# A change to a kernel

A Trainium2 kernel in raw Bass. Each change is traced through the code before it is run; then its result is given, and at the end why.

## The inputs

The reference program's inputs, by name, type and shape:

~~~text
x: float32 [3125, 64]
src: int32 [53125]
dst: int32 [53125]
edge_attr_16: float32 [53125, 16]
L0_gnn_W1: float32 [64, 64]
L0_gnn_b1: float32 [64]
L0_gnn_W2: float32 [64, 64]
L0_gnn_b2: float32 [64]
L0_gnn_gamma: float32 [64]
L0_gnn_beta: float32 [64]
L1_gnn_W1: float32 [64, 256]
L1_gnn_b1: float32 [256]
L1_gnn_W2: float32 [256, 256]
L1_gnn_b2: float32 [256]
L1_gnn_W3: float32 [256, 64]
L1_gnn_b3: float32 [64]
L2_gnn_enc_W: float32 [64, 64]
L2_gnn_enc_b: float32 [64]
L2_gnn_msg_W1: float32 [3, 144, 64]
L2_gnn_msg_b1: float32 [3, 64]
L2_gnn_msg_W2: float32 [3, 64, 64]
L2_gnn_msg_b2: float32 [3, 64]
L2_gnn_gru_Wih: float32 [3, 64, 192]
L2_gnn_gru_Whh: float32 [3, 64, 192]
L2_gnn_gru_bih: float32 [3, 192]
L2_gnn_gru_bhh: float32 [3, 192]
L2_gnn_ro_W1: float32 [64, 64]
L2_gnn_ro_b1: float32 [64]
L2_gnn_ro_W2: float32 [64, 64]
L2_gnn_ro_b2: float32 [64]
L3_gnn_W1: float32 [64, 64]
L3_gnn_a_src1: float32 [64]
L3_gnn_a_dst1: float32 [64]
L3_gnn_b1: float32 [64]
L3_gnn_W2: float32 [64, 64]
L3_gnn_a_src2: float32 [64]
L3_gnn_a_dst2: float32 [64]
L3_gnn_b2: float32 [64]
~~~

## The kernel

This version passes the check below. Parts that the changes do not touch are left out, as marked.

~~~python
from contextlib import ExitStack
import concourse.bass as bass
from concourse import mybir
F32 = mybir.dt.float32
I32 = mybir.dt.int32
I16 = mybir.dt.int16
BF16 = mybir.dt.bfloat16
ALU = mybir.AluOpType
ACT = mybir.ActivationFunctionType
AX = mybir.AxisListType
P = 128
N, E, D = 3125, 53125, 64
NT = -(-N // P)
NP = NT * P
COLS, GROUPS = 8, 4
SPAN = COLS * GROUPS
L = -(-E // P)
L = -(-L // SPAN) * SPAN
EP = P * L
NG = L // COLS
TRIPS = L // SPAN
# ... lines 22 to 27 stand in the diff
NC = -(-NP // CH)
BN_EPS = LN_EPS = 1e-5
SLOPE = 0.2
BIG = 1e30
NLAYER = 3
# ... lines 33 to 35 left out
NORM = [("std", "A"), ("norm", "V")]
PHASES = {
# ... lines 38 to 55 stand in the diff
    names = [name for name, _ in PHASES[phase]]
    return [(names[k], step - k) for step in range(NC + len(names) - 1) for k in reversed(range(len(names)))
# ... lines 58 to 68 left out
    def __init__(self, k, hot, width=D, fed=(0, 0, 0, 0), lent=(0, 0, 0, 0)):
        self.k, self.hot, self.width, self.u, self.fed, self.lent = k, hot, width, sum(hot), fed, lent
# ... lines 71 to 105 left out
EBANK = 6
# ... lines 107 to 111 left out
def slot_of(k, g):
    return (k * NG + g) % RING
def stores_before(k, g):
    return (k * NG + g) // RING
def tiles(c):
    return range(c * CH // P, min(NT, (c + 1) * CH // P))
def cols(c):
    return slice(c * CH, min(NP, (c + 1) * CH))
class Chain:
    def __init__(self, eng, sem):
        self.eng, self.sem, self.n = eng, sem, 0
    def link(self, ins):
        ins.then_inc(self.sem, 1)
        self.n += 1
        self.eng.wait_ge(self.sem, self.n)
# ... lines 127 to 130 left out
def build(nc, a, out):
    with ExitStack() as ctx:
        ctx.enter_context(nc.allow_non_contiguous_dma(reason="a few columns of one value per partition"))
        def sb(name, shape, dt=F32):
            return ctx.enter_context(nc.sbuf_tensor(name, shape, dt))
        def sem(name):
            return ctx.enter_context(nc.semaphore(name))
        def dram(name, shape, dt=F32):
# ... lines 139 to 152 left out
        FM = [big[:, PLACE[k] * NP:(PLACE[k] + 1) * NP] for k in range(8)]
        spans = sb("spans", [P, NP])
# ... lines 155 to 160 left out
        xN = sb("xN", [P, NT, D])
        nodes = sb("nodes", [P, NT * (W + WG)])
        yN = nodes[:, 0:NT * W].rearrange("p (t d) -> p t d", t=NT)
        gN = nodes[:, NT * W:].rearrange("p (t d) -> p t d", t=NT)
        ringG = sb("ringG", [P, RING, COLS * WG])
# ... lines 166 to 176 left out
        ident = sb("ident", [P, P])
# ... lines 178 to 184 left out
        has = sb("has", [P, NT])
# ... lines 186 to 192 stand in the diff
        end_i = sb("end_i", [P, NT], I32)
# ... lines 194 to 199 left out
        below = sb("below", [P, 2])
# ... lines 201 to 208 stand in the diff
        tails = sb("tails", [P, W + 2])
# ... lines 210 to 212 left out
        last_row = sb("last_row", [1, P])
# ... lines 214 to 227 stand in the diff
        w_e_parts = sb("w_e_parts", [P, 3, NLAYER * D], BF16)
        w_e_mix = sb("w_e_mix", [P, NLAYER * D], BF16)
        node_minus = sb("node_minus", [P, NT])
        b_pq = sb("b_pq", [P, NLAYER, 2 * D])
        w_m2 = sb("w_m2", [W, NLAYER, D])
        w_rz = sb("w_rz", [P, NLAYER, P])
# ... lines 234 to 242 stand in the diff
        def hot_of(way):
# ... lines 244 to 269 left out
        ps = ctx.enter_context(nc.psum_tensor("ps", [P, 8, 512], F32))
# ... lines 271 to 279 left out
        filled, done_a, done_v = sem("filled"), sem("done_a"), sem("done_v")
# ... lines 281 to 293 left out
        edge_product, edge_added = sem("edge_product"), sem("edge_added")
# ... lines 295 to 297 left out
        sums_in = [sem(f"sums_in{c}") for c in range(NC)]
# ... lines 299 to 302 left out
        maxima_ready, maxima_turned = sem("maxima_ready"), sem("maxima_turned")
# ... lines 304 to 309 stand in the diff
            return (done_a if WHO[name] == "A" else done_v), DONE_AT[name, c]
        src_d, dst_d, x_d, ef_d = a["src"], a["dst"], a["x"], a["edge_attr_16"]
# ... lines 312 to 317 stand in the diff
            return x[:, tiles(c).start:tiles(c).stop, 0:width]
        def rows_of(k, g):
            return ringG[:, slot_of(k, g), 0:COLS * PASSES[k].width]
# ... lines 321 to 326 stand in the diff
# ... lines 327 to 332 left out
        weight_loads = [
            (w01[:], a["L0_gnn_W1"]), (w02[:], a["L0_gnn_W2"]),
            (c0[:, 0:1], a["L0_gnn_b1"].unsqueeze(1)), (c0[:, 1:2], a["L0_gnn_b2"].unsqueeze(1)),
            (c0[:, 2:3], a["L0_gnn_gamma"].unsqueeze(1)), (c0[:, 3:4], a["L0_gnn_beta"].unsqueeze(1)),
            (w11[:], a["L1_gnn_W1"]), (w12[:], a["L1_gnn_W2"].rearrange("(k p) n -> p k n", p=P)),
# ... lines 338 to 344 stand in the diff
            (w_m2[0:D], a["L2_gnn_msg_W2"].rearrange("l k n -> k l n")),
# ... lines 346 to 349 left out
# ... lines 350 to 357 stand in the diff
            weight_loads.append((w_e[n * EF:(n + 1) * EF].rearrange("k (l n) -> k l n", l=NLAYER),
                                 a["L2_gnn_msg_W1"][:, 2 * D:, :].rearrange("l k n -> k l n")))
# ... lines 360 to 368 stand in the diff
        block = ctx.enter_context(nc.Block())
        @block.sync
        def _(sp):
# ... lines 372 to 492 left out
            for l in range(NLAYER):
# ... lines 494 to 496 left out
                for c in range(NC):
# ... lines 498 to 503 stand in the diff
# ... lines 504 to 508 left out
            for l in range(2):
                next_sources(5 + l)
                for c in range(NC):
                    sp.wait_ge(*done(f"gh{l}", c))
                    sp.dma_start(chunk_of(tab[5 + l], c), chunk(gN, c, WG)).then_inc(table_out, 16)
                    sp.dma_start(chunk_of(adtab[l], c), chunk(adN, c, 2)).then_inc(adtab_out, 16)
# ... lines 515 to 518 left out
                for i in range(TRIPS):
# ... lines 520 to 526 stand in the diff
                                 yN[:, t.start:t.stop, 0:D]).then_inc(out_done, 16)
            sp.dma_start(out[full * P:N], yN[0:N - full * P, full, 0:D]).then_inc(out_done, 16)
            sp.wait_ge(out_done, 16 * (-(-full * P // CH) + 1))
# ... lines 530 to 598 left out
        def _(act):
# ... lines 600 to 671 left out
            def drain(out_ap, in_ap, fn, bias=0.0):
                return nc.scalar.activation(out_ap, in_ap, fn, bias=bias)
            def run_wave(phase, work):
                for name, c in wave(phase):
                    if WHO[name] == "A":
                        if is_filled(name):
                            act.wait_ge(*FILL(name, c))
                        work[name](c, cols(c)).then_inc(done_a, 1)
            def bank(c, lo=0, hi=D):
                n = cols(c)
# ... lines 682 to 693 stand in the diff
                nc.scalar.copy(hot_stage_h[n][:], hot_stage[n][:]).then_inc(hot_src_made, 1)
# ... lines 695 to 701 left out
            act.dma_start(sums_w[EP:EP + 1, :], zeros[0:1, 0:WG]).then_inc(zeros_out, 16)
            act_pass(0)
# ... lines 704 to 715 stand in the diff
                                                           scale=bn[:, 5:6]),
                "l0_std": std("l0_back")})
            act_pass(1)
            run_wave("gin1", {
                "l1_T": turn_to(FM[0]),
                "l1_w1a": lambda c, n: drain(FM[1][:, n], bank(c, 0, P), ACT.Relu, c1[:, 0:1]),
# ... lines 722 to 731 stand in the diff
                    drain(FM[4][D:P, n], bank(c), ACT.Sigmoid, b_z[0:D, l, 0:1])
                    return drain(FM[3][D:P, n], bank(c, D, P), ACT.Sigmoid, b_r[D:P, l, 0:1])
                def new_value(c, n, l=l):
                    act.wait_ge(*done(f"cell{l}", c))
                    return drain(FM[5][D:P, n], FM[5][D:P, n], ACT.Tanh, b_n[D:P, l, 0:1])
# ... lines 737 to 754 stand in the diff
            link = chain.link
            def wide(value, width=D):
                return value.unsqueeze(2).to_broadcast([P, value.shape[1], width])
            def leaky(out_ap, in_ap):
                return v.scalar_tensor_tensor(out_ap, in_ap, SLOPE, in_ap, ALU.mult, ALU.max)
            def banked(c, width=D):
                return ps[:, c, :].rearrange("p (t d) -> p t d", d=P)[:, 0:len(tiles(c)), 0:width]
            def run_wave(phase, work):
                for name, c in wave(phase):
                    if WHO[name] == "V":
                        work[name](c).then_inc(done_v, 1)
                        v.wait_ge(*done(name, c))
# ... lines 767 to 775 left out
            def start_piece(k, i, q):
# ... lines 777 to 781 left out
# ... lines 782 to 787 stand in the diff
                    v.wait_ge(bank_done, BANKS_BEFORE[k] + i * way.banks)
            def make_tile(k, i, q, x):
                way, m = PASSES[k], k * TRIPS + i
                if x < len(way.mine(q)):
                    t = way.mine(q)[x]
                    ins = v.tensor_scalar(hot_of(way)[t], src_hot[m % 2][:, 0:way.u * P], node_f[:, t:t + 1], None,
# ... lines 794 to 892 left out
            def attend_trip(l, i):
# ... lines 894 to 896 left out
                for j in range(GROUPS):
# ... lines 898 to 915 left out
                    for u in range(COLS):
# ... lines 917 to 921 left out
                        ins = v.scalar_tensor_tensor(rows[:, u, 1:WG], before, expo[:, g % 2, 0, u:u + 1],
# ... lines 923 to 926 left out
                        else:
# ... lines 928 to 943 stand in the diff
                    v.wait_ge(*done(prefix + "_std", c))
                    r = rstd[:, t.start:t.stop]
                    link(v.reciprocal(r, r))
                    return v.tensor_tensor(chunk(dst, c), chunk(yN, c), wide(r), ALU.mult)
                return go
            def back(name):
# ... lines 950 to 956 stand in the diff
                    v.wait_ge(sums_in[c], 16 * len(tiles(c)) * (k + 1))
                    v.wait_ge(*FILL(name, c))
                    link(v.tensor_tensor(chunk(yN, c), chunk(gN, c), banked(c), ALU.add))
                    return extra(c)
                return go
            def add_x(c):
                return v.tensor_tensor(chunk(yN, c), chunk(yN, c), chunk(xN, c), ALU.add)
            def message_table(l):
                def go(c):
                    v.wait_ge(*FILL(f"pq{l}", c))
                    return v.tensor_tensor(chunk(pq, c, P), banked(c, P), b_pq[:, l, :].unsqueeze(1).to_broadcast(
                        [P, len(tiles(c)), P]), ALU.add)
                return go
# ... lines 970 to 975 left out
# ... lines 976 to 981 stand in the diff
# ... lines 982 to 1027 left out
            v.tensor_scalar(last_row[:], pen_row[:, 1:P + 1], -1.0, None, ALU.is_lt).then_inc(lasts_ready, 1)
# ... lines 1029 to 1034 stand in the diff
            link(v.tensor_tensor(w_e[:], w_e[:], w_e_parts[:, 0], ALU.subtract))
            link(v.tensor_copy(w_e_parts[:, 1], w_e[:]))
            v.tensor_tensor(w_e_parts[:, 2], w_e[:], w_e_parts[:, 1], ALU.subtract).then_inc(w_e_split, 1)
# ... lines 1038 to 1050 left out
            link(v.tensor_scalar(FM[1], FM[1], tail[:, 0:1], None, ALU.is_le))
# ... lines 1052 to 1078 stand in the diff
            link(v.tensor_tensor(bn[:, 6:7], bn[:, 0:1], bn[:, 5:6], ALU.mult))
            v.tensor_tensor(bn[:, 7:8], c0[:, 3:4], bn[:, 6:7], ALU.subtract).then_inc(bn_scale_ready, 1)
# ... lines 1081 to 1084 left out
            for i in range(TRIPS):
                pooled_trip(1, i)
                if i < 8:
# ... lines 1088 to 1094 left out
                    v.tensor_tensor(ef_parts[:, 2], raw, ef_parts[:, 1], ALU.subtract).then_inc(ef_split, 1)
# ... lines 1096 to 1116 stand in the diff
                v.wait_ge(q_row_in, 16 * (l + 1))
                v.wait_ge(q_in[0], 16 * (l * (NG // QRING) + 1))
                for u in range(COLS):
                    link(running(2 + l, 0, u, ringQ[:, 0, :], q_row[:, l, :]))
# ... lines 1121 to 1129 stand in the diff
                    n = cols(c)
# ... lines 1131 to 1134 left out
                def state(c, l=l):
                    v.wait_ge(*done(f"tanh{l}", c))
                    n = cols(c)
                    h, x = STATE[:, n], FM[5][D:P, n]
# ... lines 1139 to 1150 stand in the diff
                v.wait_ge(ad_row_in, 16 * (l + 1))
                link(v.tensor_tensor_scan(ad_e[:, :, 0], same[:], ad_e[:, :, 0], ad_row[:, l, 0:1], ALU.mult, ALU.add))
                make_unit(k, 1)
# ... lines 1154 to 1161 stand in the diff
                v.tensor_tensor_scan(car_row[:, 1, ::-1], pen_row[:, 1:P + 1][:, ::-1], car_row[:, 0, ::-1], -BIG,
# ... lines 1163 to 1167 left out
                v.wait_ge(tail_scale, l + 1)
# ... lines 1169 to 1209 stand in the diff
            def run_wave(phase, work):
                names = [name for name, _ in PHASES[phase]]
                for name, c in wave(phase):
                    if is_filled(name):
                        k = names.index(name)
                        if k:
                            pe.wait_ge(*done(names[k - 1], c))
                        work[name](c).then_inc(filled, 1)
            def carries(tails, width=D):
                def go(c):
                    for j, t in enumerate(tiles(c)):
                        mm = pe.matmul(ps[:, c, j * P:j * P + width], spans[:, t * P:(t + 1) * P], tails,
                                       start=True, stop=True)
                    return mm
                return go
            def turn(source, width=D):
                def go(c):
                    for j, t in enumerate(tiles(c)):
# ... lines 1228 to 1239 stand in the diff
                    for q, (wt, x) in enumerate(pairs):
                        mm = pe.matmul(ps[0:rows, c, 0:n.stop - n.start], wt, x[:, n], start=(q == 0),
                                       stop=(q == len(pairs) - 1))
                    return mm
                return go
            def node_product(x, wt, width):
                def go(c):
                    for j, t in enumerate(tiles(c)):
                        mm = pe.matmul(ps[:, c, j * P:j * P + width], x[:, t * P:(t + 1) * P], wt, start=True,
                                       stop=True)
                    return mm
                return go
# ... lines 1252 to 1322 left out
            pe.transpose(ps[0:1, 7, 0:P], flag[:, 4:5], ident[:]).then_inc(pens_turned, 1)
            pe.wait_ge(lasts_ready, 1)
            pe.transpose(ps[:, 7, 0:1], last_row[:], ones[0:1, :]).then_inc(lasts_turned, 1)
# ... lines 1326 to 1335 stand in the diff
                fetch_unit(1, trip_of(i))
            pe.wait_ge(summed, 2 * NG)
            run_wave("gin1", {
                "l1_carry": carries(last_row_of(1)), "l1_T": turn(yN),
# ... lines 1340 to 1360 stand in the diff
            for l in range(2):
# ... lines 1362 to 1367 left out
                pe.transpose(ps[0:1, 7, 0:P], running_max[:, L:L + 1], ident[:]).then_inc(maxima_turned, 1)
# ... lines 1369 to 1376 stand in the diff
# ... lines 1377 to 1397 left out
~~~

## The check

Each version is built for the chip and then run in the instruction-level simulator with its race detector on. The run must end, and the outputs must be finite and agree with the reference within bounds. A version can fail by a data race, a semaphore race, a deadlock, NaN or inf, wrong values, a read of memory that it has not written, or a refusal by the build. The simulator fills memory that was never written with NaN and refuses most reads of bytes that still belong to an earlier tile. The race detector takes semaphore waits and drains, with what follows from them, as order. Queue order serves between TensorE's matmuls and transposes, except in the row-tile case below; on another engine it does not order a compute instruction's write after an earlier compute instruction's read, whatever the distance. It also counts as data races, when nothing orders them, two engines on one PSUM bank and 32-partition quadrant, reads included; two matmuls from different row tiles of one tiling mode into one bank and quadrant; and two Pool instructions in which different Q7 cores both read or both write the same 16 partitions, the cores being counted from each operand's start partition. A wait on an engine's compute instruction covers its earlier compute instructions. Most reads of SBUF or PSUM bytes last written under another tensor's name are refused, padding included.

## Change 1, to the kernel above

~~~diff
--- before.py
+++ after.py
@@ -22,6 +22,7 @@
 RING, QRING, ERING = 8, 4, 4
 W = D + 1
 WG = D + 2
+WX = D + 3
 HID = 256
 EF = 16
 CH = 512
@@ -38,18 +39,18 @@
     "gin0": [("l0_carry", "V"), ("l0_T", "A"), ("l0_w1", "A"), ("l0_w2", "A"), ("l0_stats", "V")],
     "gin0_end": [("l0_bn", "A"), ("l0_back", "V")] + [("l0_" + n, w) for n, w in NORM],
     "gin1": [("l1_carry", "V"), ("l1_T", "A"), ("l1_w1a", "A"), ("l1_w1b", "A"), ("l1_w2a", "A"), ("l1_w2b", "A"),
-             ("l1_w3", "A"), ("l1_back", "V")] + [("l1_" + n, w) for n, w in NORM]
-            + [("l2_T", "A"), ("enc", "A"), ("pq0", "V")],
+             ("l1_back", "V")] + [("l1_" + n, w) for n, w in NORM] + [("l2_T", "A"), ("pq0", "V")],
+    "enc": [("enc", "A")],
 }
 for _l in range(NLAYER):
-    PHASES[f"gru{_l}"] = [(f"carry{_l}", "V"), (f"T{_l}", "A"), (f"agg{_l}", "A"), (f"rz{_l}", "A"),
+    PHASES[f"gru{_l}"] = [(f"T{_l}", "A"), (f"agg{_l}", "A"), (f"rz{_l}", "A"),
                           (f"cell{_l}", "V"), (f"tanh{_l}", "A"), (f"state{_l}", "V")]
     PHASES[f"gru{_l}"] += ([(f"pq{_l + 1}", "V")] if _l < NLAYER - 1 else
-                           [("ro1", "A"), ("ro2", "A"), ("l2_back", "V")] + [("l2_" + n, w) for n, w in NORM]
-                           + [("gT0", "A"), ("gh0", "V")])
-PHASES["gat0"] = [("gmax0", "V"), ("gexp0", "A"), ("gmix0", "V"), ("gT1", "A"), ("gh1", "V")]
-PHASES["gat1"] = [("gmax1", "V"), ("gexp1", "A"), ("gmix1", "V")] + [("l3_" + n, w) for n, w in NORM]
-UNFILLED = ("std", "norm", "tanh", "state", "gmix", "gexp", "stats", "bn")
+                           [("ro1", "A"), ("l2_back", "V")] + [("l2_" + n, w) for n, w in NORM]
+                           + [("gT0", "A"), ("gh0", "A")])
+PHASES["gat0"] = [("gtop0", "V"), ("gexp0", "A"), ("gmix0", "V"), ("gT1", "A"), ("gh1", "A")]
+PHASES["gat1"] = [("gtop1", "V"), ("gexp1", "A"), ("gmix1", "V")]
+UNFILLED = ("std", "norm", "tanh", "state", "gtop", "gmix", "gexp", "stats", "bn")
 def is_filled(name):
     return not any(u in name for u in UNFILLED)
 def wave(phase):
@@ -186,7 +187,6 @@
         no_edge = sb("no_edge", [P, NT])
         deg = sb("deg", [P, NT])
         tmp = sb("tmp", [P, NT])
-        tmp2 = sb("tmp2", [P, NT])
         top = sb("top", [P, NT])
         gap3 = sb("gap3", [P, NT, 3])
         start_i = sb("start_i", [P, NT], I32)
@@ -201,8 +201,10 @@
         flag = sb("flag", [P, 6])
         stat = sb("stat", [P, NT])
         rstd = sb("rstd", [P, NT])
+        eps = sb("eps", [P, 1])
         adN = sb("adN", [P, NT, 2])
-        self_s = sb("self_s", [P, NT])
+        three = sb("three", [P, NT, 3])
+        top_beside = sb("top_beside", [P, NT])
         pair = sb("pair", [P, 2, 2, COLS])
         expo = sb("expo", [P, 2, 2, COLS])
         alpha = sb("alpha", [P, COLS])
@@ -214,14 +216,17 @@
         val_row = sb("val_row", [1, P])
         car_row = sb("car_row", [1, 2, P])
         bn = sb("bn", [D, 8])
-        bn_chunk = sb("bn_chunk", [D, 4, NC])
+        bn_chunk = sb("bn_chunk", [D, NC, 6])
         w01, w02 = sb("w01", [D, D]), sb("w02", [D, D])
         c0 = sb("c0", [D, 4])
         w11 = sb("w11", [D, HID])
         w12 = sb("w12", [P, 2, HID])
         w13 = sb("w13", [P, 2, D])
         c1 = sb("c1", [P, 4])
-        c13 = sb("c13", [D, 1])
+        b13 = sb("b13", [1, 4, D])
+        ones_row = sb("ones_row", [1, P])
+        centre = sb("centre", [D, D])
+        off_mean = sb("off_mean", [P, 4])
         enc_w, enc_b = sb("enc_w", [D, P]), sb("enc_b", [P, 1])
         w_pq = sb("w_pq", [P, NLAYER, 2 * D])
         w_e = sb("w_e", [P, NLAYER * D])
@@ -234,9 +239,12 @@
         w_n = sb("w_n", [P, NLAYER, P])
         b_z, b_r = sb("b_z", [P, NLAYER, 2]), sb("b_r", [P, NLAYER, 2])
         b_n = sb("b_n", [P, NLAYER, 2])
-        ro1, ro2, c_ro = sb("ro1", [P, D]), sb("ro2", [D, D]), sb("c_ro", [D, 2])
+        ro1, ro2, c_ro = sb("ro1", [P, W]), sb("ro2", [W, D]), sb("c_ro", [W, 1])
+        ew_pq = sb("ew_pq", [D, 2 * D])
         gw = sb("gw", [D, 2, D])
-        g_src, g_dst, g_b = sb("g_src", [P, 2, D]), sb("g_dst", [P, 2, D]), sb("g_b", [P, 2, D])
+        gwx = sb("gwx", [D, 2, WX])
+        g_a = sb("g_a", [D, 2, 3])
+        g_b0, g_b1 = sb("g_b0", [D, 1]), sb("g_b1", [P, D])
         def split_of(way):
             return FM[7].bitcast(BF16)[:, 0:NT * 3 * way.width].rearrange("p (t j) -> p t j", t=NT)
         beyond = big[:, 6 * NP:8 * NP]
@@ -304,6 +312,9 @@
         carries_ready, carries_turned = sem("carries_ready"), sem("carries_turned")
         tail_gap, tail_scale, tails_ready = sem("tail_gap"), sem("tail_scale"), sem("tails_ready")
         bn_scale_ready, bn_done = sem("bn_scale_ready"), sem("bn_done")
+        spread_ready, spread_done = sem("spread_ready"), sem("spread_done")
+        prep_filled, prep_drained = sem("prep_filled"), sem("prep_drained")
+        deg_ready, carried, node_weighted, normed = sem("deg_ready"), sem("carried"), sem("node_weighted"), sem("normed")
         out_done = sem("out_done")
         OPEN = 8
         def done(name, c):
@@ -312,6 +323,9 @@
         FILL = lambda name, c: (filled, FILLED_AT[name, c])
         STATE = FM[1][D:P]
         pq = FM[6].rearrange("p (t d) -> p t d", t=NT)
+        turned = FM[2][:, 0:3 * D]
+        enc_wide = FM[2][:, 3 * D:3 * D + P]
+        before_part = FM[7][:, 0:NT * W].rearrange("p (t d) -> p t d", d=W)
         def chunk_of(table, c):
             return table.rearrange("(t p) d -> p t d", p=P)[:, tiles(c).start:tiles(c).stop]
         def chunk(x, c, width=D):
@@ -321,6 +335,8 @@
         def last_row_of(k):
             w = PASSES[k].width
             return rows_of(k, NG - 1)[:, (COLS - 1) * w:]
+        def last_row_wide(k):
+            return ringG[:, slot_of(k, NG - 1), (COLS - 1) * D:COLS * D + 1]
         ef_raw_d = ef_d.rearrange("f (h x) -> (f h) x", h=8)
         def ef_mix_d(k):
             return ef_mix[k * EF:(k + 1) * EF].rearrange("f (h x) -> (f h) x", h=8)
@@ -338,7 +354,6 @@
             (w13[:], a["L1_gnn_W3"].rearrange("(k p) n -> p k n", p=P)),
             (c1[:, 0:1], a["L1_gnn_b1"][0:P].unsqueeze(1)), (c1[:, 1:2], a["L1_gnn_b1"][P:HID].unsqueeze(1)),
             (c1[:, 2:3], a["L1_gnn_b2"][0:P].unsqueeze(1)), (c1[:, 3:4], a["L1_gnn_b2"][P:HID].unsqueeze(1)),
-            (c13[:], a["L1_gnn_b3"].unsqueeze(1)),
             (enc_w[:, D:P], a["L2_gnn_enc_W"]), (enc_b[D:P], a["L2_gnn_enc_b"].unsqueeze(1)),
             (w_pq[D:P, :, 0:D], a["L2_gnn_msg_W1"][:, 0:D, :].rearrange("l k n -> k l n")),
             (w_pq[D:P, :, D:2 * D], a["L2_gnn_msg_W1"][:, D:2 * D, :].rearrange("l k n -> k l n")),
@@ -350,8 +365,9 @@
             (b_r[D:P, :, 0], bih[:, :, 0]), (b_r[D:P, :, 1], bhh[:, :, 0]),
             (b_z[0:D, :, 0], bih[:, :, 1]), (b_z[0:D, :, 1], bhh[:, :, 1]),
             (b_n[D:P, :, 0], bih[:, :, 2]), (b_n[D:P, :, 1], bhh[:, :, 2]),
-            (ro1[D:P], a["L2_gnn_ro_W1"]), (ro2[:], a["L2_gnn_ro_W2"]),
-            (c_ro[:, 0:1], a["L2_gnn_ro_b1"].unsqueeze(1)), (c_ro[:, 1:2], a["L2_gnn_ro_b2"].unsqueeze(1)),
+            (ro1[D:P, 0:D], a["L2_gnn_ro_W1"]), (ro2[0:D], a["L2_gnn_ro_W2"]),
+            (c_ro[0:D, 0:1], a["L2_gnn_ro_b1"].unsqueeze(1)), (ro2[D:W], a["L2_gnn_ro_b2"].unsqueeze(0)),
+            (g_b0[:], a["L3_gnn_b1"].unsqueeze(1)), (g_b1[:], a["L3_gnn_b2"].partition_broadcast(P)),
             (b_pq[:, :, D:2 * D], a["L2_gnn_msg_b1"].partition_broadcast(P)),
         ]
         for n in range(len(COMBOS)):
@@ -360,9 +376,11 @@
         for l in range(2):
             weight_loads += [
                 (gw[:, l, :], a[f"L3_gnn_W{l + 1}"]),
-                (g_src[:, l, :], a[f"L3_gnn_a_src{l + 1}"].partition_broadcast(P)),
-                (g_dst[:, l, :], a[f"L3_gnn_a_dst{l + 1}"].partition_broadcast(P)),
-                (g_b[:, l, :], a[f"L3_gnn_b{l + 1}"].partition_broadcast(P))]
+                (g_a[:, l, 0:1], a[f"L3_gnn_a_src{l + 1}"].unsqueeze(1)),
+                (g_a[:, l, 1:2], a[f"L3_gnn_a_dst{l + 1}"].unsqueeze(1)),
+                (g_a[:, l, 2:3], a[f"L3_gnn_a_src{l + 1}"].unsqueeze(1))]
+        for j in range(4):
+            weight_loads.append((b13[:, j, :], a["L1_gnn_b3"].unsqueeze(0)))
         def lent_by(m):
             return len(TILES) * sum(any(PASSES[n // TRIPS].lent) for n in range(m + 1)) if any(
                 PASSES[m // TRIPS].lent) else 0
@@ -498,6 +516,8 @@
                     sp.wait_ge(*done(f"pq{l}", c))
                     sp.dma_start(chunk_of(tab[2 + l], c), chunk(pq, c)).then_inc(table_out, 16)
                     sp.dma_start(chunk_of(qtab[l], c), chunk(pq, c, 2 * D)[:, :, D:]).then_inc(qtable_out, 16)
+                if l == 0:
+                    sp.wait_ge(*FILL("enc", NC - 1))
                 feed_unit(2 + l, 0)
                 sp.wait_ge(q_scattered, 16 * NT * (l + 1))
                 sp.wait_ge(split_ready, 3 + l)
@@ -520,7 +540,7 @@
                     trip(5 + l, i)
             full = N // P
             for c in range(NC):
-                sp.wait_ge(*done("l3_norm", c))
+                sp.wait_ge(normed, c + 1)
                 t = range(tiles(c).start, min(tiles(c).stop, full))
                 if len(t):
                     sp.dma_start(out[t.start * P:t.stop * P].rearrange("(t p) d -> p t d", p=P),
@@ -682,12 +702,20 @@
                 return ps[lo:hi, c, 0:n.stop - n.start]
             def turn_to(array, rows=D):
                 return lambda c, n: drain(array[0:rows, n], bank(c, 0, rows), ACT.Copy)
+            def deviation(out_ap, squares):
+                return nc.scalar.activation(out_ap, squares, ACT.Sqrt, bias=eps[:], scale=1.0 / D)
             def std(prev):
                 def go(c, n):
                     act.wait_ge(*done(prev, c))
                     t = tiles(c)
-                    return drain(rstd[:, t.start:t.stop], stat[:, t.start:t.stop], ACT.Sqrt)
+                    return deviation(rstd[:, t.start:t.stop], stat[:, t.start:t.stop])
                 return go
+            def turned_banks(c, lo, hi):
+                return ps[:, c, :].rearrange("p (t d) -> p t d", d=P)[:, 0:len(tiles(c)), lo:hi]
+            def attention_table(c, n):
+                nc.scalar.copy(chunk(gN, c, W), turned_banks(c, 0, W))
+                nc.scalar.copy(chunk(adN, c, 2), turned_banks(c, W, WX))
+                return nc.scalar.copy(chunk(yN, c), turned_banks(c, 1, W))
             act.sem_inc(evicted, OPEN)
             for n in range(len(HOT_SETS)):
                 act.wait_ge(hot_src_in, 16 * len(HOT_SETS))
@@ -704,12 +732,22 @@
             act.wait_ge(weights_in, 16 * len(weight_loads))
             for q in range(len(TILES)):
                 act.wait_ge(hot_kept[q], 16 * TRIPS)
+            act.wait_ge(prep_filled, 1)
+            nc.scalar.copy(turned[:, 0:D], ps[:, 7, 0:D]).then_inc(prep_drained, 1)
+            nc.scalar.copy(turned[0:D, D:3 * D], ps[0:D, 7, D:3 * D]).then_inc(prep_drained, 1)
+            nc.scalar.activation(enc_wide[D:P], ident[D:P, :], ACT.Identity, bias=enc_b[D:P], scale=0.0
+                                 ).then_inc(prep_drained, 1)
+            act.wait_ge(prep_filled, 2)
+            nc.scalar.copy(ew_pq[:], ps[0:D, 7, 3 * D:3 * D + P]).then_inc(prep_drained, 1)
+            for l in range(2):
+                nc.scalar.copy(gwx[:, l, 0:1], ps[0:D, 6, 4 * l:4 * l + 1])
+                nc.scalar.copy(gwx[:, l, W:WX], ps[0:D, 6, 4 * l + 1:4 * l + 3])
             run_wave("gin0", {
                 "l0_T": turn_to(FM[0]),
                 "l0_w1": lambda c, n: drain(FM[1][0:D, n], bank(c), ACT.Relu, c0[:, 0:1]),
                 "l0_w2": lambda c, n: drain(FM[2][0:D, n], bank(c), ACT.Identity, c0[:, 1:2])})
             act.wait_ge(bn_scale_ready, 1)
-            nc.scalar.activation(bn[:, 3:4], bn[:, 2:3], ACT.Sqrt).then_inc(bn_done, 1)
+            nc.scalar.activation(bn[:, 3:4], bn[:, 1:2], ACT.Sqrt, bias=eps[0:D]).then_inc(bn_done, 1)
             act.wait_ge(bn_scale_ready, 2)
             run_wave("gin0_end", {
                 "l0_bn": lambda c, n: nc.scalar.activation(FM[1][0:D, n], FM[2][0:D, n], ACT.Relu, bias=bn[:, 7:8],
@@ -722,10 +760,8 @@
                 "l1_w1b": lambda c, n: drain(FM[2][:, n], bank(c, 0, P), ACT.Relu, c1[:, 1:2]),
                 "l1_w2a": lambda c, n: drain(FM[3][:, n], bank(c, 0, P), ACT.Relu, c1[:, 2:3]),
                 "l1_w2b": lambda c, n: drain(FM[4][:, n], bank(c, 0, P), ACT.Relu, c1[:, 3:4]),
-                "l1_w3": lambda c, n: drain(FM[5][0:D, n], bank(c), ACT.Identity, c13[:]),
-                "l1_std": std("l1_back"),
-                "l2_T": turn_to(FM[0]),
-                "enc": lambda c, n: drain(STATE[:, n], bank(c, D, P), ACT.Identity, enc_b[D:P])})
+                "l1_std": std("l1_back"), "l2_T": turn_to(FM[0])})
+            run_wave("enc", {"enc": lambda c, n: drain(STATE[:, n], bank(c, D, P), ACT.Identity, enc_b[D:P])})
             for l in range(NLAYER):
                 act_pass(2 + l)
                 def gates(c, n, l=l):
@@ -737,18 +773,26 @@
                 run_wave(f"gru{l}", {
                     f"T{l}": turn_to(FM[0], W), f"agg{l}": lambda c, n: drain(FM[1][0:D, n], bank(c), ACT.Copy),
                     f"rz{l}": gates, f"tanh{l}": new_value,
-                    "ro1": lambda c, n: drain(FM[2][0:D, n], bank(c), ACT.Relu, c_ro[:, 0:1]),
-                    "ro2": lambda c, n: drain(FM[3][0:D, n], bank(c), ACT.Identity, c_ro[:, 1:2]),
-                    "l2_std": std("l2_back"), "gT0": turn_to(FM[0])})
+                    "ro1": lambda c, n: drain(FM[2][0:W, n], bank(c, 0, W), ACT.Relu, c_ro[:, 0:1]),
+                    "l2_std": std("l2_back"), "gT0": turn_to(FM[0]), "gh0": attention_table})
             for l in range(2):
                 act_pass(5 + l)
                 act.wait_ge(tail_gap, l + 1)
                 nc.scalar.activation(tail_max[:, 1:2], tail_max[:, 1:2], ACT.Exp).then_inc(tail_scale, 1)
                 def node_weights(c, n, l=l):
-                    act.wait_ge(*done(f"gmax{l}", c))
+                    act.wait_ge(*done(f"gtop{l}", c))
                     t = tiles(c)
-                    return drain(gap3[:, t.start:t.stop], gap3[:, t.start:t.stop], ACT.Exp)
-                run_wave(f"gat{l}", {f"gexp{l}": node_weights, "gT1": turn_to(FM[0]), "l3_std": std("gmix1")})
+                    drain(gap3[:, t.start:t.stop], gap3[:, t.start:t.stop], ACT.Exp).then_inc(node_weighted, 1)
+                    act.wait_ge(node_weighted, l * NC + c + 1)
+                    for j, x in enumerate(t):
+                        ins = nc.scalar.activation(before_part[:, x, :], ps[:, c, j * P:j * P + W], ACT.Copy,
+                                                   scale=gap3[:, x, 1:2])
+                    return ins
+                run_wave(f"gat{l}", {
+                    f"gexp{l}": node_weights,
+                    "gT1": lambda c, n: drain(FM[0][0:D, n], bank(c), ACT.Relu, g_b0[:]), "gh1": attention_table})
+            act.wait_ge(spread_ready, 1)
+            deviation(rstd[:], stat[:]).then_inc(spread_done, 1)
         @block.vector
         def _(v):
             chain = Chain(v, vchain)
@@ -782,6 +826,8 @@
                 if i == 0:
                     if q == 0 and k:
                         v.wait_ge(bank_done, BANKS_BEFORE[k])
+                    if q == 0 and k == 2:
+                        v.wait_ge(*FILL("enc", NC - 1))
                 elif q < len(TILES) - 1:
                     v.wait_ge(hot_used, (len(TILES) - 1) * (m - 1) + q + 1)
                 else:
@@ -928,16 +974,15 @@
                             ins.then_inc(summed, 1)
                         if ahead is not None and u % 2 == 0:
                             make_tile(k, ahead, j, 3 + u // 2)
-            def variance(c):
-                y, t = chunk(yN, c), tiles(c)
-                sq = chunk(FM[7][:, 0:NT * D].rearrange("p (t d) -> p t d", d=D), c)
-                st = stat[:, t.start:t.stop]
-                link(v.tensor_reduce(st, y, AX.X, ALU.add))
-                link(v.tensor_scalar(st, st, 1.0 / D, None, ALU.mult))
-                link(v.tensor_tensor(y, y, wide(st), ALU.subtract))
+            def mean_out(x, width=D):
+                st = off_mean[0:x.shape[0], 0:x.shape[1]]
+                link(v.tensor_reduce(st, x, AX.X, ALU.add))
+                link(v.scalar_tensor_tensor(x, st.unsqueeze(2).to_broadcast([x.shape[0], x.shape[1], width]), -1.0 / D, x,
+                                            ALU.mult, ALU.add))
+            def spread(c):
+                t, y, sq = tiles(c), chunk(yN, c), chunk(gN, c)
                 link(v.tensor_tensor(sq, y, y, ALU.mult))
-                link(v.tensor_reduce(st, sq, AX.X, ALU.add))
-                return v.tensor_scalar(st, st, 1.0 / D, LN_EPS, ALU.mult, ALU.add)
+                return v.tensor_reduce(stat[:, t.start:t.stop], sq, AX.X, ALU.add)
             def norm(prefix, dst):
                 def go(c):
                     t = tiles(c)
@@ -950,7 +995,7 @@
                 def go(c):
                     v.wait_ge(*FILL(name, c))
                     link(v.tensor_tensor(chunk(yN, c), chunk(xN, c), banked(c), ALU.add))
-                    return variance(c)
+                    return spread(c)
                 return go
             def node_sums(name, k, extra):
                 def go(c):
@@ -976,6 +1021,11 @@
             link(v.memset(w_n[D:P, :, 0:D], 0.0))
             link(v.memset(running_max[:, 0:1], -BIG))
             link(v.memset(pen_row[:], -BIG))
+            link(v.memset(ringG[:, :, COLS * D:COLS * D + 1], 0.0))
+            link(v.memset(ones_row[:], 1.0))
+            link(v.memset(eps[:], LN_EPS))
+            link(v.memset(ro1[D:P, D:W], 0.0))
+            link(v.memset(c_ro[D:W, :], 1.0))
             v.wait_ge(consts_made, 7)
             link(v.tensor_copy(node_f[:], node_i[:]))
             link(v.tensor_scalar(node_minus[:], node_f[:], -1.0, None, ALU.mult))
@@ -1029,6 +1079,13 @@
             v.wait_ge(lasts_turned, 1)
             link(v.tensor_copy(last_of[:], ps[:, 7, 0:1]))
             v.wait_ge(weights_in, 16 * len(weight_loads))
+            link(v.tensor_scalar(centre[:], ident[0:D, 0:D], -1.0 / D, None, ALU.add))
+            link(v.tensor_copy(gwx[:, :, 1:W], gw[:]))
+            mean_out(w13[:])
+            mean_out(b13[:])
+            mean_out(ro2[:].unsqueeze(1))
+            mean_out(gwx[:, 1:2, 1:W])
+            mean_out(g_b1[:].unsqueeze(1))
             link(v.tensor_tensor(b_z[0:D, :, 0], b_z[0:D, :, 0], b_z[0:D, :, 1], ALU.add))
             link(v.tensor_tensor(b_r[D:P, :, 0], b_r[D:P, :, 0], b_r[D:P, :, 1], ALU.add))
             link(v.tensor_copy(w_e_parts[:, 0], w_e[:]))
@@ -1052,27 +1109,14 @@
             v.scalar_tensor_tensor(spans[:], FM[6], tail[:, 1:2], FM[1], ALU.is_gt, ALU.mult).then_inc(prep_done, 1)
             pooled_trip(0, 12)
             def chunk_stats(c):
+                mean_out(chunk(xN, c))
                 v.wait_ge(*done("l0_w2", c))
-                n = slice(c * CH, min(N, (c + 1) * CH))
-                h, off = FM[2][0:D, n], FM[3][0:D, n]
-                link(v.tensor_reduce(bn_chunk[:, 0, c:c + 1], h, AX.X, ALU.add))
-                link(v.tensor_scalar(bn_chunk[:, 1, c:c + 1], bn_chunk[:, 0, c:c + 1], 1.0 / (n.stop - n.start), None,
-                                     ALU.mult))
-                link(v.tensor_scalar(off, h, bn_chunk[:, 1, c:c + 1], None, ALU.subtract))
-                link(v.tensor_tensor(off, off, off, ALU.mult))
-                return v.tensor_reduce(bn_chunk[:, 2, c:c + 1], off, AX.X, ALU.add)
-            link(v.memset(bn_chunk[:, 3, 0:NC - 1], float(CH)))
-            link(v.memset(bn_chunk[:, 3, NC - 1:NC], float(N - (NC - 1) * CH)))
+                return v.bn_stats(bn_chunk[:, c, :], FM[2][0:D, c * CH:min(N, (c + 1) * CH)])
+            v.wait_ge(prep_drained, 4)
+            link(v.tensor_tensor(b_pq[:, 0, :], b_pq[:, 0, :], ps[:, 7, 3 * D + P:3 * D + 2 * P], ALU.add))
             run_wave("gin0", {"l0_carry": node_sums("l0_carry", 0, add_x), "l0_stats": chunk_stats})
-            link(v.tensor_reduce(bn[:, 0:1], bn_chunk[:, 0, :], AX.X, ALU.add))
-            link(v.tensor_scalar(bn[:, 0:1], bn[:, 0:1], 1.0 / N, None, ALU.mult))
-            off = bn_chunk[:, 1, :]
-            link(v.tensor_scalar(off, off, bn[:, 0:1], None, ALU.subtract))
-            link(v.tensor_tensor(off, off, off, ALU.mult))
-            link(v.tensor_tensor(off, off, bn_chunk[:, 3, :], ALU.mult))
-            link(v.tensor_tensor(off, off, bn_chunk[:, 2, :], ALU.add))
-            link(v.tensor_reduce(bn[:, 1:2], off, AX.X, ALU.add))
-            v.tensor_scalar(bn[:, 2:3], bn[:, 1:2], 1.0 / N, BN_EPS, ALU.mult, ALU.add).then_inc(bn_scale_ready, 1)
+            link(v.bn_aggr(bn[:, 0:2], bn_chunk[:].rearrange("p c s -> p (c s)")))
+            v.sem_inc(bn_scale_ready, 1)
             v.wait_ge(bn_done, 1)
             link(v.reciprocal(bn[:, 4:5], bn[:, 3:4]))
             link(v.tensor_tensor(bn[:, 5:6], bn[:, 4:5], c0[:, 2:3], ALU.mult))
@@ -1096,21 +1140,6 @@
             v.wait_ge(table_out, 16 * NC)
             run_wave("gin1", {"l1_carry": node_sums("l1_carry", 1, add_x), "l1_back": back("l1_back"),
                               "l1_norm": norm("l1", xN), "pq0": message_table(0)})
-            def attention_table(l):
-                def go(c):
-                    v.wait_ge(*FILL(f"gh{l}", c))
-                    t = tiles(c)
-                    y, g, logits = chunk(yN, c), chunk(gN, c, WG), chunk(adN, c, 2)
-                    prod = chunk(FM[7][:, 0:NT * D].rearrange("p (t d) -> p t d", d=D), c)
-                    link(v.tensor_copy(y, banked(c)))
-                    link(v.tensor_copy(g[:, :, 1:W], y))
-                    link(v.memset(g[:, :, W:WG], 1.0))
-                    for o, vec in ((1, g_src), (0, g_dst)):
-                        link(v.tensor_tensor(prod, y, vec[:, l, :].unsqueeze(1).to_broadcast([P, len(t), D]),
-                                             ALU.mult))
-                        link(v.tensor_reduce(logits[:, :, o], prod, AX.X, ALU.add))
-                    return v.tensor_copy(g[:, :, 0], logits[:, :, 1])
-                return go
             for l in range(NLAYER):
                 split_table(2 + l, pq[:, :, 0:D])
                 make_unit(2 + l, 0)
@@ -1121,9 +1150,9 @@
                 make_unit(2 + l, 1)
                 for i in range(TRIPS):
                     message_trip(l, i)
-                def count_edges(c):
-                    t = tiles(c)
-                    return v.tensor_copy(yN[:, t.start:t.stop, D], deg[:, t.start:t.stop])
+                if l == NLAYER - 1:
+                    link(v.memset(gN[:, :, W:WG], 1.0))
+                v.tensor_copy(gN[:, :, D], deg[:]).then_inc(deg_ready, 1)
                 def cell(c, l=l):
                     v.wait_ge(*FILL(f"cell{l}", c))
                     v.wait_ge(*done(f"rz{l}", c))
@@ -1139,12 +1168,11 @@
                     link(v.tensor_tensor(h, h, x, ALU.subtract))
                     link(v.tensor_tensor(h, h, FM[4][D:P, n], ALU.mult))
                     return v.tensor_tensor(h, h, x, ALU.add)
-                run_wave(f"gru{l}", {f"carry{l}": node_sums(f"carry{l}", 2 + l, count_edges), f"cell{l}": cell,
-                                     f"state{l}": state, f"pq{l + 1}": message_table(l + 1),
-                                     "l2_back": back("l2_back"), "l2_norm": norm("l2", xN),
-                                     "gh0": attention_table(0)})
+                run_wave(f"gru{l}", {f"cell{l}": cell, f"state{l}": state, f"pq{l + 1}": message_table(l + 1),
+                                     "l2_back": back("l2_back"), "l2_norm": norm("l2", xN)})
             for l in range(2):
                 k = 5 + l
+                v.wait_ge(*done(f"gh{l}", NC - 1))
                 split_table(k, gN)
                 make_unit(k, 0)
                 v.wait_ge(ad_in, 16 * (l + 1))
@@ -1154,8 +1182,11 @@
                 for i in range(TRIPS):
                     attend_trip(l, i)
                 v.sem_inc(maxima_ready, 1)
-                link(v.tensor_tensor(self_s[:], adN[:, :, 0], adN[:, :, 1], ALU.add))
-                link(leaky(self_s[:], self_s[:]))
+                own, beside_it, itself = (three[:, :, x] for x in range(3))
+                link(v.tensor_tensor(itself, adN[:, :, 0], adN[:, :, 1], ALU.add))
+                link(leaky(itself, itself))
+                if l:
+                    link(v.tensor_tensor(xN[:], xN[:], g_b1[:].unsqueeze(1).to_broadcast([P, NT, D]), ALU.add))
                 v.wait_ge(maxima_turned, l + 1)
                 link(v.tensor_copy(val_row[:], ps[0:1, 7, 0:P]))
                 link(v.tensor_tensor_scan(car_row[:, 0], pen_row[:, 0:P], val_row[:], -BIG, ALU.add, ALU.max))
@@ -1169,41 +1200,40 @@
                 link(v.tensor_scalar(tails[:, 0:W], last_row_of(k)[:, 1:WG], tail_max[:, 1:2], None, ALU.mult))
                 link(v.tensor_tensor(tails[:, W:W + 1], tail_max[:, 0:1], last_of[:], ALU.mult))
                 v.tensor_copy(tails[:, W + 1:W + 2], last_of[:]).then_inc(tails_ready, 1)
-                def node_maxima(c, l=l, k=k):
+                v.wait_ge(carried, l + 1)
+                spanned = ps[:].rearrange("p c n -> p (c n)").rearrange("p (t d) -> p t d", d=P)[:, 0:NT]
+                link(v.tensor_scalar(beside_it, spanned[:, :, W + 1], BIG, -BIG, ALU.mult, ALU.add))
+                link(v.tensor_tensor(beside_it, beside_it, spanned[:, :, W], ALU.add))
+                link(v.tensor_tensor(top_beside[:], beside_it, itself, ALU.max))
+                def node_maxima(c, k=k, own=own):
                     v.wait_ge(sums_in[c], 16 * len(tiles(c)) * (k + 1))
-                    v.wait_ge(*FILL(f"gmax{l}", c))
                     t = slice(tiles(c).start, tiles(c).stop)
-                    spanned = banked(c, W + 2)
-                    link(v.tensor_tensor(tmp[:, t], no_edge[:, t], gN[:, t, 0], ALU.add))
-                    link(v.tensor_scalar(tmp2[:, t], spanned[:, :, W + 1], BIG, -BIG, ALU.mult, ALU.add))
-                    link(v.tensor_tensor(tmp2[:, t], tmp2[:, t], spanned[:, :, W], ALU.add))
-                    link(v.tensor_tensor(top[:, t], tmp[:, t], tmp2[:, t], ALU.max))
-                    link(v.tensor_tensor(top[:, t], top[:, t], self_s[:, t], ALU.max))
-                    link(v.tensor_tensor(gap3[:, t, 0], tmp[:, t], top[:, t], ALU.subtract))
-                    link(v.tensor_tensor(gap3[:, t, 1], tmp2[:, t], top[:, t], ALU.subtract))
-                    return v.tensor_tensor(gap3[:, t, 2], self_s[:, t], top[:, t], ALU.subtract)
+                    link(v.tensor_tensor(own[:, t], no_edge[:, t], gN[:, t, 0], ALU.add))
+                    link(v.tensor_tensor(top[:, t], own[:, t], top_beside[:, t], ALU.max))
+                    return v.tensor_tensor(gap3[:, t], three[:, t], wide(top[:, t], 3), ALU.subtract)
                 def attend(c, l=l):
                     v.wait_ge(*done(f"gexp{l}", c))
                     t = slice(tiles(c).start, tiles(c).stop)
                     y, rows = chunk(yN, c), gN[:, t, 1:WG]
-                    part = chunk(FM[7][:, 0:NT * W].rearrange("p (t d) -> p t d", d=W), c, W)
                     link(v.tensor_tensor(rows, rows, wide(gap3[:, t, 0], W), ALU.mult))
-                    link(v.tensor_tensor(part, banked(c, W), wide(gap3[:, t, 1], W), ALU.mult))
-                    link(v.tensor_tensor(rows, rows, part, ALU.add))
+                    link(v.tensor_tensor(rows, rows, before_part[:, t], ALU.add))
                     link(v.tensor_tensor(y, y, wide(gap3[:, t, 2]), ALU.mult))
                     link(v.tensor_tensor(y, y, gN[:, t, 1:W], ALU.add))
-                    link(v.tensor_tensor(tmp[:, t], gN[:, t, W], gap3[:, t, 2], ALU.add))
-                    link(v.tensor_scalar(tmp[:, t], tmp[:, t], 1e-16, None, ALU.add))
+                    link(v.scalar_tensor_tensor(tmp[:, t], gN[:, t, W], 1e-16, gap3[:, t, 2], ALU.add, ALU.add))
                     link(v.reciprocal(tmp[:, t], tmp[:, t]))
+                    if l == 0:
+                        link(v.memset(gN[:, t, W:WG], 1.0))
+                        return v.tensor_tensor(y, y, wide(tmp[:, t]), ALU.mult)
                     link(v.tensor_tensor(y, y, wide(tmp[:, t]), ALU.mult))
-                    link(v.tensor_tensor(y, y, g_b[:, l, :].unsqueeze(1).to_broadcast([P, len(tiles(c)), D]),
-                                         ALU.add))
-                    if l == 0:
-                        return v.tensor_scalar(y, y, 0.0, None, ALU.max)
                     link(add_x(c))
-                    return variance(c)
-                run_wave(f"gat{l}", {f"gmax{l}": node_maxima, f"gmix{l}": attend, "gh1": attention_table(1),
-                                     "l3_norm": norm("l3", yN)})
+                    return spread(c)
+                run_wave(f"gat{l}", {f"gtop{l}": node_maxima, f"gmix{l}": attend})
+            v.sem_inc(spread_ready, 1)
+            v.wait_ge(spread_done, 1)
+            link(v.reciprocal(rstd[:], rstd[:]))
+            for c in range(NC):
+                t = tiles(c)
+                v.tensor_tensor(chunk(yN, c), chunk(yN, c), wide(rstd[:, t.start:t.stop]), ALU.mult).then_inc(normed, 1)
         @block.tensor
         def _(pe):
             pe.wait_ge(consts_made, 7)
@@ -1228,12 +1258,25 @@
                         mm = pe.transpose(ps[0:width, c, j * P:(j + 1) * P], source[:, t, 0:width], ident[:])
                     return mm
                 return go
-            def turn_back(source):
+            def gathered_turned(l):
                 def go(c):
+                    n = cols(c)
+                    pe.wait_ge(sums_in[c], 16 * len(tiles(c)) * (3 + l))
+                    pe.matmul(ps[0:W, c, 0:n.stop - n.start], last_row_wide(2 + l), spans[:, n], start=True, stop=False)
                     for j, t in enumerate(tiles(c)):
-                        mm = pe.transpose(ps[:, c, j * P:j * P + D], source[0:D, t * P:(t + 1) * P], ident[0:D, 0:D])
+                        mm = pe.matmul(ps[0:W, c, j * P:(j + 1) * P], gN[:, t, 0:W], ident[:], start=False,
+                                       stop=(t == tiles(c).stop - 1))
                     return mm
                 return go
+            def last_layer(c):
+                m = len(tiles(c))
+                pe.matmul(ps[:, c, :].rearrange("p (t d) -> p t d", d=P)[:, 0:m, 0:D], ones_row[:], b13[:, 0:m, :],
+                          start=True, stop=False)
+                for j, t in enumerate(tiles(c)):
+                    for x in range(2):
+                        mm = pe.matmul(ps[:, c, j * P:j * P + D], FM[3 + x][:, t * P:(t + 1) * P], w13[:, x, :],
+                                       start=False, stop=(x == 1 and j == m - 1))
+                return mm
             def product(pairs, rows=D):
                 def go(c):
                     n = cols(c)
@@ -1326,10 +1369,22 @@
             with pe.Fori(11, TRIPS) as i:
                 fetch_unit(0, trip_of(i))
             pe.wait_ge(weights_in, 16 * len(weight_loads))
+            pe.transpose(ps[:, 7, 0:D], enc_w[:], ident[0:D, 0:D])
+            for l in range(2):
+                mm = pe.transpose(ps[0:D, 7, (1 + l) * D:(2 + l) * D], gw[:, l, :], ident[0:D, 0:D])
+            mm.then_inc(prep_filled, 1)
+            pe.wait_ge(prep_drained, 3)
+            at = 3 * D
+            pe.matmul(ps[0:D, 7, at:at + P], turned[D:P, 0:D], w_pq[D:P, 0, :], start=True, stop=True)
+            for l in range(2):
+                pe.matmul(ps[0:D, 6, 4 * l:4 * l + 3], turned[0:D, (1 + l) * D:(2 + l) * D], g_a[:, l, :],
+                          start=True, stop=True)
+            pe.matmul(ps[:, 7, at + P:at + 2 * P], enc_wide[D:P, :], w_pq[D:P, 0, :], start=True, stop=True
+                      ).then_inc(prep_filled, 1)
             pe.wait_ge(summed, NG)
             run_wave("gin0", {"l0_carry": carries(last_row_of(0)), "l0_T": turn(yN),
                               "l0_w1": product([(w01[:], FM[0][0:D])]), "l0_w2": product([(w02[:], FM[1][0:D])])})
-            run_wave("gin0_end", {"l0_back": turn_back(FM[1])})
+            run_wave("gin0_end", {"l0_back": node_product(FM[1][0:D], centre[:], D)})
             pe.wait_ge(split_ready, 2)
             fetch_unit(1, trip_of(0), True)
             with pe.Fori(1, TRIPS) as i:
@@ -1340,21 +1395,21 @@
                 "l1_w1a": product([(w11[:, 0:P], FM[0][0:D])], P), "l1_w1b": product([(w11[:, P:HID], FM[0][0:D])], P),
                 "l1_w2a": product([(w12[:, 0, 0:P], FM[1]), (w12[:, 1, 0:P], FM[2])], P),
                 "l1_w2b": product([(w12[:, 0, P:HID], FM[1]), (w12[:, 1, P:HID], FM[2])], P),
-                "l1_w3": product([(w13[:, 0, :], FM[3]), (w13[:, 1, :], FM[4])]), "l1_back": turn_back(FM[5]),
-                "l2_T": turn(xN), "enc": product([(enc_w[:], FM[0][0:D])], P),
-                "pq0": node_product(STATE, w_pq[D:P, 0, :], 2 * D)})
+                "l1_back": last_layer, "l2_T": turn(xN), "pq0": node_product(FM[0][0:D], ew_pq[:], 2 * D)})
+            for c in range(NC):
+                pe.wait_ge(*done("pq0", c))
+            run_wave("enc", {"enc": product([(enc_w[:], FM[0][0:D])], P)})
             for l in range(NLAYER):
                 pe.wait_ge(split_ready, 3 + l)
                 if l == 0:
                     pe.wait_ge(w_e_in, 16 * len(COMBOS))
                 message_pass(l)
                 pe.wait_ge(summed, (3 + l) * NG)
-                work = {f"carry{l}": carries(last_row_of(2 + l)), f"T{l}": turn(yN, W),
-                        f"agg{l}": product([(w_m2[:, l, :], FM[0][0:W])]),
+                pe.wait_ge(deg_ready, l + 1)
+                work = {f"T{l}": gathered_turned(l), f"agg{l}": product([(w_m2[:, l, :], FM[0][0:W])]),
                         f"rz{l}": product([(w_rz[:, l, :], FM[1])], P), f"cell{l}": product([(w_n[:, l, :], FM[1])], P),
-                        "ro1": product([(ro1[D:P], STATE)]), "ro2": product([(ro2[:], FM[2][0:D])]),
-                        "l2_back": turn_back(FM[3]), "gT0": turn(xN),
-                        "gh0": node_product(FM[0][0:D], gw[:, 0, :], D)}
+                        "ro1": product([(ro1[D:P], STATE)], W), "l2_back": node_product(FM[2][0:W], ro2[:], D),
+                        "gT0": turn(xN), "gh0": node_product(FM[0][0:D], gwx[:, 0, :], WX)}
                 if l < NLAYER - 1:
                     work[f"pq{l + 1}"] = node_product(STATE, w_pq[D:P, l + 1, :], 2 * D)
                 run_wave(f"gru{l}", work)
@@ -1369,8 +1424,10 @@
                 pe.wait_ge(carries_ready, l + 1)
                 pe.transpose(ps[:, 7, 0:1], car_row[:, 1, :], ones[0:1, :]).then_inc(carries_turned, 1)
                 pe.wait_ge(tails_ready, l + 1)
-                run_wave(f"gat{l}", {f"gmax{l}": carries(tails[:], W + 2), "gT1": turn(yN),
-                                     "gh1": node_product(FM[0][0:D], gw[:, 1, :], D)})
+                for c in range(NC):
+                    mm = carries(tails[:], W + 2)(c)
+                mm.then_inc(carried, 1)
+                run_wave(f"gat{l}", {"gT1": turn(yN), "gh1": node_product(FM[0][0:D], gwx[:, 1, :], WX)})
 _LAID_OUT = ("x", "src", "dst", "edge_attr_16")
 def kernel(**inputs):
     import numpy as np
~~~

### Trace

1. Hunks in order.
- `WX = 67`; PHASES drop `l1_w3`, `carry{l}`, `ro2`, `l3_*`; `enc` becomes its own phase; `gh` moves to ScalarE; `gtop` is unfilled.
- SBUF: `eps`, `three`, `top_beside`, `b13`, `ones_row`, `centre`, `off_mean`, `ew_pq`, `gwx`, `g_a`, `g_b0`, `g_b1` are new; `ro1`, `ro2`, `c_ro` change shape; `bn_chunk` is [64, 7, 6].
- Eight new semaphores; views `turned` and `enc_wide` (FM[2]), `before_part` (FM[7]), `last_row_wide`.
- Weight loads follow the new tensors.
- SP: waits on `FILL("enc", 6)` and `normed`.
- ACT: `deviation`, `attention_table`, prep copies out of banks 7 and 6, `node_weights` reading banks, final Sqrt.
- DVE: enc wait, `mean_out`, `spread`, memsets, `bn_stats`, `b_pq` add from bank 7, `deg_ready`, `spanned` reads, final norm.
- PE: prep transposes and matmuls, `gathered_turned`, `last_layer`, enc wave, carries loop.

2. Sizes. NT = 25, NP = 3200, NC = 7; chunks 0 to 5 hold 4 tiles, chunk 6 one. L = 416, NG = 52, TRIPS = 13. Chunk c uses bank c. SBUF growth is a few KiB and the total cannot be formed.

3. Bank 7, first round. PE waits `weights_in`, then transposes into columns 0:192. Earlier users: DVE copies `last_of` from `ps[:, 7, 0:1]` after `lasts_turned`. Is the PE write ordered after that read? Pass 0 (PE `Fori(11, TRIPS)`) consumes tiles that DVE makes, but those waits are left out, so this stays unjudged. ACT waits `prep_filled >= 1`, gives `prep_drained` 1, 2, 3; PE waits 3 before writing again. That round is closed by `pe.wait_ge(prep_drained, 3)`.

4. Prep, second round. After `prep_filled` = 2, ACT copies `ew_pq` from `ps[0:D, 7, 192:320]` and gives `prep_drained` 4. DVE waits 4 before reading `ps[:, 7, 320:448]`, so the two readers of bank 7 do not overlap. The `ew_pq` and `enc_wide` matmuls both start at partition 64, one row tile, bank 7; the `g_a` matmuls start at partition 0 and go to bank 6. The transposes (rows from 0) ended before `prep_drained` 3. No crossing of row tiles within a bank.

5. The `gwx` copies. ACT then issues four copies from `ps[0:D, 6, ...]` with no increment. Is the next PE write to bank 6 ordered after them? Wave gin0 has names carry, T, w1, w2, stats, in order `(names[k], step - k)`, k descending. PE at step s: w2(s-3), w1(s-2), T(s-1), carry(s). `l0_carry` chunk 6 is at step 6; before it PE has waited `done("l0_T", 0)` at step 2, an ACT instruction after the copies. A wait on a compute instruction covers the engine's earlier compute instructions, so bank 6 is safe. The prep write into bank 6 (EBANK) against earlier drains of pass 0 depends on lines left out; ACT's `act_pass(0)` precedes `prep_drained`, which covers ScalarE readers.

6. `turned` and `enc_wide` in FM[2]. ACT writes them after `hot_kept` waits; PE reads them; `l0_w2` overwrites FM[2] after a `filled` wait that covers those matmuls. Earlier users of FM[2] are left out. `turned[:, 0:D]` needs `enc_w[:, 0:D]` written; the old `enc` product read all of `enc_w`, its memset sits in omitted lines. `enc_wide` = 0 × ident + `enc_b`, finite, giving `enc_b @ w_pq` on every row.

7. `gwx` writers. DVE writes columns 1:65, ACT columns 0 and 65:67: disjoint bytes. `mean_out(gwx[:, 1:2, 1:W])` centres the copy only; logits use uncentred `gw`. Column order src, dst, src gives `gN[...,0]` = src, `adN` = (dst, src), matching the removed `(1, g_src), (0, g_dst)`.

8. `mean_out(chunk(xN, c))` centres xN in `chunk_stats`. DVE order at step s: stats(s-4), carry(s), so `add_x(c)` read xN four steps earlier, under `run_wave`'s `done` wait. `off_mean` needs at most 4 columns. A DMA reading xN at that time is not printed.

9. `spread` writes squares into `gN[:, t, 0:64]`. gin0_end: gN last read by `node_sums`, linked. gin1: `l1_back(c)` comes after `l1_carry(c)`. gru2: `l2_back(c)` follows PE's read `T2(c)` through the chain of `done` waits. Against the next gather into gN the waits are left out.

10. `bn_stats` over chunks of 512 columns and a last of 53. `bn_aggr` has to weight by count; the Trainium skill does not say how it does. `link` followed by `sem_inc` waits for completion first, so `bn_scale_ready` is sound.

11. `last_layer`. One `start=True` matmul writes m×64 strided columns on 128 partitions; later ones accumulate on the same columns. The first has K = 1, the rest K = 128: different tile sizes, so not row tiles of one mode. `gathered_turned`: the first matmul covers `ps[0:65, c, 0:n]`, the rest add gN transposed. `last_row_wide` ends at column 512 of a 528-wide slot. The memset zeroes it, passes of width 64 write 0:512, width 66 comes only at k = 5. The omitted PASSES list decides widths; column 64 then adds zero to `deg`.

12. `v.tensor_copy(gN[:, :, D], deg[:])`. The gather of node sums also writes gN, signalled by `sums_in`. The removed `node_sums` read only `chunk(gN, c)`, 64 columns. If the gather moves 64 columns the bytes are disjoint; `zeros[0:1, 0:WG]` goes to `sums_w`, which suggests a separate wide table. The gather lines are left out. The next layer's copy against PE's read: `state(6)` follows `T(6)` by `done` waits.

13. enc wave. PE waits `done("pq0", c)` for all c before rewriting banks. Later bank writes in `message_pass(0)` against ACT's enc drains: ACT's wave precedes `act_pass(2)`, but PE's credit waits are left out, and `evicted` starts at `OPEN = 8`. The new DVE and SP waits cover only the fill, which protects FM[0]. Can PE write a bank before the drain? For `message_pass`, no printed line orders the drain. This is an open suspicion.

14. `attention_table`. Three ACT reads of one bank on one engine. The yN write follows DVE's norm through gT. `gN[:, :, W]` is set by DVE memsets ahead of `gh` via done chains; at l = 2 the memset races only with a gather wider than 65. DVE waits `done(gh, 6)` before `split_table`.

15. gat phases. DVE reads `spanned` (tiles 0 to 24, banks 0 to 6) after `carried`, linked, before `gtop(0)`; ACT reads bank c after `done(gtop, c)`. PE `gT1(c)` waits `gmix0(c)`, which waited `gexp0(c)`. `node_weighted` runs 1 to 14 with self-waits. `before_part` in FM[7] aliases `split_of`; `gtop` follows the pass, `tails_ready` and `carried`, which cover PE's reads. `split_table(6)` follows `gmix0`. Bias and ReLU move to the gT1 drain correctly.

16. Weighing. No printed line gives a certain fault. Open points include the enc drains against pass 2 (step 13) and the gather width (step 12), both decided by unseen lines, and `bn_aggr` (step 10). The riskiest printed access, the unsignalled bank 6 copies, is closed by `pe.wait_ge(*done(names[k - 1], c))` on `l0_T`. A pass is the likeliest single outcome, a data race the next.

Verdict before the run: it passes the check (chance of passing: 57 in 100).

### Result

The version failed with a data race.

~~~text
PsumBankConflict: PSUM bank conflict (core 0): Activation READ(ps) and the earlier PE WRITE(ps) both use PSUM bank 6, partitions 64-95, and nothing orders them: the earlier instruction is PE instruction #7487 and engine Activation is only synchronized with PE instructions through #7479.
Prior Instruction I-34005 :  PE Matmult out=[dt.float32@ps_set+3520:[[4096, 128], [1, 64]]] in=[dt.bfloat16@w_e_mix_set:[[192, 128], [1, 64]], dt.bfloat16@edge_side_set+4992:[[8448, 128], [1, 128]]] start_tensor_calc=True stop_tensor_calc=True tile_size=(128, 128) tile_position=(0, 0)  update:S[edge_product]++1
Current Instruction I-10951 : ACT Activation wait:S[filled]>=105 out=[dt.float32@big_set+1663872:[[25600, 64], [1, 128]]] in=[dt.float32@ps_set+265216:[[4096, 64], [1, 128]], dt.float32@enc_b_set+64:[[1, 64], [1, 1]], 1, 0] func=ActivationFunctionType.Identity  update:S[done_a]++1
~~~

## Trying a fix

Step 13's suspicion holds. `filled` >= 105 (28 + 7 + 63 + 7) makes the Activation read, I-10951, the `enc` drain of chunk 6; PE #7487, counting `edge_product`, writes that bank, 6. PE needs the last `enc` drain before `message_pass(0)`; other printed phase ends hold.

~~~diff
--- before.py
+++ after.py
@@ -1400,4 +1400,5 @@
                 pe.wait_ge(*done("pq0", c))
             run_wave("enc", {"enc": product([(enc_w[:], FM[0][0:D])], P)})
+            pe.wait_ge(*done("enc", NC - 1))
             for l in range(NLAYER):
                 pe.wait_ge(split_ready, 3 + l)
~~~

The wait holds PE until ScalarE has drained chunk 6, and with it the six earlier chunks, so no edge product meets an `enc` read. Those drains need only fills that PE has already given, so no deadlock follows. The risk is what the early stop hid: the `deg` column beside the gather into `gN`, and the attention phases. Those appear ordered, though unseen gather lines leave doubt. Chance of passing: 70 in 100.

The patched version passed the check.

The run confirms the missing order between the `enc` drains and pass 2. The patch cures the race; it was not run on a chip. It gives up any overlap of PE's pass 2 with the last drains. The cause's "other printed phase ends hold" goes too far: after `gh0` and `gh1`, DVE waits for the last drain in a printed line, but PE's wait before the next pass would stand in left-out lines 1362 to 1367. The passing run is consistent with such a wait.

## Why change 1 failed

The deciding rule is in the check and in the Trainium skill, "PSUM — Partial Sum Buffer": two engines must not use one bank and quadrant at once, even at different columns. By that page a chip raises a collision error and the reader may get wrong data, here into `STATE` (not run). Before the change `("pq0", "V")` followed `("enc", "A")`, so PE's `run_wave` waited for every `enc` drain.

The trace in hindsight. Step 13 reached the place: "no printed line orders the drain. This is an open suspicion." Step 16 then filed it as "decided by unseen lines" and named the unsignalled bank 6 copies as the riskiest printed access, though it had found them closed.

No step listed the wait lost by reordering PHASES. The printed `run_wave` shows that a filled stage after `enc` makes PE wait `done("enc", c)`, and that a one-stage phase has `k = 0` and no successor. The trace also never joined chunk 6 using bank 6 (step 2) with `EBANK` (step 5) for this drain. A lost wait with no printed replacement should have ranked a race first.

The open points of steps 10 and 12 stand unchanged in the patched version and did not fail in the simulator.

To carry over. When a stage moves to the end of a wave or into its own phase, list the waits that its former successor supplied, and find the line that makes TensorE wait for its last PSUM drain before the bank is written again. A wait on the fill does not order the drain.
